# Moving the loads of the kept near-diagonal adjacency blocks to the scalar engine's DMA queue, with per-diagonal completion semaphores, ring-only lane counting, and a new order of the kept rows

A Trainium2 kernel in raw Bass, reviewed for correctness before it was run.

## The reference

~~~python
import numpy as np
import jax
import jax.numpy as jnp
def _softmax(x, axis=-1):
    return jax.nn.softmax(x, axis=axis)
def _gelu(x):
    return jax.nn.gelu(x, approximate=True)
def _silu(x):
    return jax.nn.silu(x)
def _sigmoid(x):
    return jax.nn.sigmoid(x)
def _layernorm(x, axis=-1, eps=1e-05):
    m = jnp.mean(x, axis=axis, keepdims=True)
    v = jnp.var(x, axis=axis, keepdims=True)
    return (x - m) / jnp.sqrt(v + eps)
def _scatter_add(tgt, idx, src, axis=0):
    return tgt.at[idx].add(src)
def _segment_sum(src, seg, n):
    return jax.ops.segment_sum(src, seg, n)
kernel_name = 'mk_adj_resnorm_d1_adj_r2_fc2b85'
def setup_inputs(seed: int=0):
    np.random.seed(seed)
    _w = jnp.asarray
    def _rec_inputs():
        import jax
        import jax.numpy as jnp
        _gk = jax.random.key(seed)
        x = -0.000929 + 1 * jax.random.normal(jax.random.fold_in(_gk, 1), (8192, 128), jnp.float32)
        _a = jax.random.bernoulli(jax.random.fold_in(_gk, 2), 0.000488281, (8192, 8192))
        _a = jnp.logical_or(_a, jnp.eye(8192, dtype=bool))
        _af = _a.astype(jnp.float32)
        _af = _af * jax.random.uniform(jax.random.fold_in(_gk, 3), (8192, 8192), jnp.float32, 0.05, 1)
        adj = _af
        return (x, adj)
    x, adj = _rec_inputs()
    def _L0_gnn_setup():
        import jax, jax.numpy as jnp
        import numpy as np
        N, D = (4096, 128)
        key = jax.random.key(seed)
        k1, k2 = jax.random.split(key)
        h = jax.random.normal(k1, (N, D), dtype=jnp.float32)
        adj = jax.random.uniform(k2, (N, N), dtype=jnp.float32)
        I = jnp.eye(N, dtype=jnp.float32)
        lambda_ = jnp.array(1.0, dtype=jnp.float32)
        return {'h': h, 'adj': adj, 'I': I, 'lambda_': lambda_}
    _L0_gnn_all = _L0_gnn_setup()
    _L0_gnn_in = {k: v for k, v in _L0_gnn_all.items() if k in ('lambda_',)}
    del _L0_gnn_all
    return {'x': x, 'adj': adj, 'L0_gnn_lambda_': _L0_gnn_in['lambda_']}
def reference(x, adj, L0_gnn_lambda_):
    import jax
    import jax.numpy as jnp
    def _L0_gnn_ref(h, adj, I, lambda_):
        import jax, jax.numpy as jnp
        import numpy as np
        N, D = (4096, 128)
        lambda_max = 1.0 + jax.nn.relu(lambda_)
        alpha = (2.0 * lambda_max - 2.0) / lambda_max
        beta = 2.0 / lambda_max
        Ak = alpha * I + beta * adj
        row_sum = Ak.sum(axis=1)
        d_inv_sqrt = jnp.power(row_sum, -0.5)
        d_inv_sqrt = jnp.where(jnp.isinf(d_inv_sqrt), 0.0, d_inv_sqrt)
        A = d_inv_sqrt[:, None] * Ak * d_inv_sqrt[None, :]
        return A @ h
    eye = jnp.eye(8192, dtype=adj.dtype)
    x = _layernorm(x + _L0_gnn_ref(x, adj, eye, L0_gnn_lambda_), axis=-1)
    return x
_drawn_inputs = setup_inputs
def setup_inputs(seed=0):
    import zlib
    import numpy as np
    out = dict(_drawn_inputs(seed))
    spreads = {}
    factors = {}
    for name, (base, spread) in spreads.items():
        noise = np.random.default_rng([zlib.crc32(name.encode()), seed]).standard_normal(out[name].shape)
        drawn = base * np.exp(spread * noise) if base else spread * noise
        out[name] = jnp.asarray(drawn.astype(out[name].dtype))
    for name, factor in factors.items():
        out[name] = (out[name] * factor).astype(out[name].dtype)
    return out
~~~

## The kernel before

This version passed the check below.

~~~python
from contextlib import ExitStack
import concourse.bass as bass
from concourse import mybir
ALU = mybir.AluOpType
ACT = mybir.ActivationFunctionType
AX = mybir.AxisListType
F32 = mybir.dt.float32
P = 128
K = 4
W = P * K
D = 128
EPS = 1e-5
BAND = 3
RING = 6
LANES = 4
BANKS = 4
TURN_LAG = 2
BEFORE_ROW = 2
MIXED = 4
SUMS = 2
def gnn_resnorm(nc, x, adj, lam, out):
    N = x.shape[0]
    NP = N // W
    LAST = NP - 1
    adj_rows = adj.rearrange("c r p f -> (c r p) f")
    x_rows = x.rearrange("(r p k) d -> (r p) (k d)", p=P, k=K)
    out_rows = out.rearrange("(r p k) d -> (r p) (k d)", p=P, k=K)
    class Step:
        def __init__(self, t, before):
            self.t = t
            self.held = [t] + [r for r in range(t - BAND, t) if r >= 0] if t >= 0 else []
            self.pairs = max(0, LAST - (t + 1 + BAND))
            self.tail = LAST - t - self.pairs
            self.again = max(0, t - BAND)
            self.width = 2 if t >= 0 else 1
            if before is None:
                self.load0 = self.ring0 = self.prod0 = self.sum0 = 0
            else:
                self.load0, self.ring0, self.prod0, self.sum0 = before.ends
            w, cols = self.width, self.width - 1
            self.load_tail = self.load0 + w * self.pairs
            self.ring_tail = self.ring0 + w * self.pairs
            self.load_again = self.load_tail + w * self.tail
            self.ring_again = self.ring_tail + cols * self.tail
            self.prod_pairs = self.prod0 + len(self.held)
            self.prod_tail = self.prod_pairs + cols * self.pairs
            self.prod_again = self.prod_tail + cols * self.tail
            self.sum_tail = self.sum0 + w * self.pairs
            self.sum_end = self.sum_tail + w * self.tail
            self.ends = (self.load_again + self.again, self.ring_again + self.again,
                         self.prod_again + self.again, self.sum_end)
            self.after_row = self.again - min(BEFORE_ROW, self.again)
    steps = []
    for t in range(-1, NP):
        steps.append(Step(t, steps[-1] if steps else None))
    final = steps[-1]
    def repeat(eng, count, unroll, body, first=0, apart=0):
        for s in range(first, first + apart):
            body(s, s, 0)
        first, count = first + apart, count - apart
        full = count // unroll
        if full >= 2:
            with eng.Fori(0, full) as i:
                for j in range(unroll):
                    body(i * unroll + (first + j), first + j, i)
        else:
            full = 0
        for s in range(first + full * unroll, first + count):
            body(s, s, 0)
    with ExitStack() as ctx:
        def sb(name, shape):
            return ctx.enter_context(nc.sbuf_tensor(name, shape, F32))
        def ps(name, shape):
            return ctx.enter_context(nc.psum_tensor(name, shape, F32))
        def sem(name):
            return ctx.enter_context(nc.semaphore(name))
        acc = sb("acc", [P, NP * W])
        part = sb("part", [P, NP * W])
        ring = sb("ring", [P, RING * K * W])
        held = sb("held", [P, (BAND + 1) * (BAND + 2) // 2 * K * W])
        block_sum = sb("block_sum", [P, SUMS * W])
        xin = sb("xin", [P, 2, W])
        y = sb("y", [P, 2, W])
        ones = sb("ones", [P, 1])
        neg_half = sb("neg_half", [P, K])
        ident = sb("ident", [P, P])
        lam_sb = sb("lam_sb", [P, 1])
        coef = sb("coef", [P, 8])
        alpha, beta = coef[:, 4:5], coef[:, 3:4]
        rs = sb("rs", [P, 5, K])
        d_all = sb("d_all", [P, NP * K])
        d_sq = sb("d_sq", [P, NP * K])
        own = sb("own", [P, NP * K])
        nbr = sb("nbr", [P, NP * K])
        stats = sb("stats", [P, 2, K, 6])
        mv = sb("mv", [P, 2, K, 2])
        rstd = sb("rstd", [P, 2, K])
        var_eps = sb("var_eps", [P, 2, K])
        shift = sb("shift", [P, 2, K])
        nmean = sb("nmean", [P, 2, K])
        prod = ps("prod", [P, BANKS * 512])
        row_ps = ps("row_ps", [P, 512])
        turned = ps("turned", [P, 2, 512])
        lane = [sem(f"load_lane{j}") for j in range(LANES)]
        ring_free = sem("ring_free")
        summed = sem("summed")
        part_added = sem("part_added")
        multiplied = sem("multiplied")
        gathered = sem("gathered")
        row_summed = sem("row_summed")
        pow_asked = sem("pow_asked")
        pow_done = sem("pow_done")
        y_ready = sem("y_ready")
        x_loaded = [sem(f"x_loaded{j}") for j in range(2)]
        lam_loaded = sem("lam_loaded")
        pool_set = sem("pool_set")
        ident_set = sem("ident_set")
        dve_chain = sem("dve_chain")
        pool_chain = sem("pool_chain")
        scales_ready = sem("scales_ready")
        xe_loaded = [sem(f"xe_loaded{j}") for j in range(2)]
        transposed = sem("transposed")
        nbr_scaled = sem("nbr_scaled")
        own_scaled = sem("own_scaled")
        stats_done = sem("stats_done")
        norm_ready = sem("norm_ready")
        normed = sem("normed")
        stored = [sem(f"stored{j}") for j in range(2)]
        def slot(q):
            return ring[:, bass.ds((q % RING) * (K * W), K * W)]
        def held_slot(r, c):
            d = c - r
            s = d * (d + 1) // 2 + c % (d + 1)
            return held[:, s * K * W:(s + 1) * K * W]
        def adj_block(c, r):
            return adj_rows[bass.ds((c * NP + r) * P, P), :]
        def bank(m):
            return prod[:, bass.ds((m % BANKS) * 512, 512)]
        def sum_buf(e):
            return block_sum[:, bass.ds((e % SUMS) * W, W)]
        def panel(t, r):
            return t[:, bass.ds(r * W, W)]
        def wait_load(eng, base, per, unroll, i, extra=0):
            value = base // LANES + 1 + extra + i * (per * unroll // LANES)
            if not isinstance(value, int) or value > 0:
                eng.wait_ge(lane[base % LANES], value * 16)
        def pair_unroll(w):
            return LANES // w
        def epilogue_rows():
            return final.held + list(range(final.again))
        def result(e):
            return out_buf[:, (e % 2) * W:(e % 2 + 1) * W]
        out_buf = held[:, 0:2 * W]
        own_x = held[:, 2 * W:4 * W]
        mixed = held[:, 4 * W:(4 + MIXED) * W]
        block = ctx.enter_context(nc.Block())
        @block.sync
        def _(sp):
            sp.dma_start(lam_sb[:, :], lam[0:1, 0:1].to_broadcast([P, 1])).then_inc(lam_loaded, 16)
            def load(dst, src, n, per, unroll, i):
                wait_load(sp, n, per, unroll, i, extra=-1)
                sp.dma_start(dst, src).then_inc(lane[n % LANES], 16)
            def load_ring(q, qbase, src, n, per, unroll, i):
                if qbase >= RING:
                    sp.wait_ge(ring_free, q - (RING - 1))
                load(slot(q), src, n, per, unroll, i)
            for st in steps:
                t, w = st.t, st.width
                u = pair_unroll(w)
                def pair(s, base, i):
                    n, q = st.load0 + w * base, st.ring0 + w * s
                    qb = st.ring0 + w * base
                    load_ring(q, qb, adj_block(LAST - s, t + 1), n, w, u, i)
                    if t >= 0:
                        load_ring(q + 1, qb + 1, adj_block(t, s + (t + 1)), n + 1, w, u, i)
                repeat(sp, st.pairs, u, pair, apart=RING if t < 0 else 0)
                for s in range(st.tail):
                    n, q = st.load_tail + w * s, st.ring_tail + s
                    c = LAST - st.pairs - s
                    if t >= 0 and s == 0:
                        sp.wait_ge(multiplied, st.prod_pairs)
                    load(held_slot(t + 1, c), adj_block(c, t + 1), n, 0, 0, 0)
                    if t >= 0:
                        load_ring(q, q, adj_block(t, t + 1 + st.pairs + s), n + 1, 0, 0, 0)
                def again(s, base, i):
                    load_ring(st.ring_again + s, st.ring_again + base, adj_block(t, s),
                              st.load_again + base, 1, LANES, i)
                repeat(sp, st.again, LANES, again)
        @block.tensor
        def _(pe):
            def product(rhs, m, mbase, t):
                if mbase >= BANKS:
                    pe.wait_ge(gathered, m - (BANKS - 1))
                for k in range(K):
                    mm = pe.matmul(bank(m), y[:, t % 2, k * D:(k + 1) * D], rhs[:, k * W:(k + 1) * W],
                                   start=(k == 0), stop=(k == K - 1))
                mm.then_inc(multiplied, 1)
            def row_sums(r, sums):
                pe.wait_ge(part_added, sums)
                for k in range(K):
                    mm = pe.matmul(row_ps[:, k:k + 1], part[:, r * W + k:(r + 1) * W:K], ones[:, :],
                                   start=True, stop=True)
                mm.then_inc(row_summed, 1)
            def turn(e):
                r = epilogue_rows()[e]
                pe.wait_ge(gathered, final.prod0 + e + 1)
                if e == 0:
                    pe.wait_ge(ident_set, 1)
                if e >= 2:
                    pe.wait_ge(nbr_scaled, e - 1)
                for k in range(K):
                    mm = pe.transpose(turned[:, e % 2, k * P:(k + 1) * P],
                                      acc[:, r * W + k:(r + 1) * W:K], ident[:, :])
                mm.then_inc(transposed, 1)
            pe.wait_ge(pool_set, 1)
            for st in steps:
                t, w = st.t, st.width
                u = pair_unroll(w)
                if t >= 0:
                    pe.wait_ge(y_ready, t + 1)
                    for j, r in enumerate(st.held):
                        product(held_slot(r, t), st.prod0 + j, st.prod0 + j, t)
                    def pair(s, base, i):
                        wait_load(pe, st.load0 + w * base + 1, w, u, i)
                        product(slot(st.ring0 + 1 + w * s), st.prod_pairs + s, st.prod_pairs + base, t)
                    repeat(pe, st.pairs, u, pair, apart=BANKS - 1 if t == 0 else 0)
                    for s in range(st.tail):
                        wait_load(pe, st.load_tail + w * s + 1, 0, 0, 0)
                        product(slot(st.ring_tail + s), st.prod_tail + s, st.prod_tail + s, t)
                if t == LAST:
                    break
                def again(s, base, i):
                    wait_load(pe, st.load_again + base, 1, LANES, i)
                    product(slot(st.ring_again + s), st.prod_again + s, st.prod_again + base, t)
                repeat(pe, st.again - st.after_row, LANES, again)
                row_sums(t + 1, st.sum_end)
                repeat(pe, st.after_row, LANES, again, first=st.again - st.after_row)
            for e in range(NP + TURN_LAG):
                if len(final.held) <= e < NP:
                    s = e - len(final.held)
                    wait_load(pe, final.load_again + s, 0, 0, 0)
                    product(slot(final.ring_again + s), final.prod0 + e, final.prod0 + e, LAST)
                if e >= len(final.held):
                    for f in range(e - TURN_LAG if e > len(final.held) else 0, e - TURN_LAG + 1):
                        turn(f)
        @block.vector
        def _(dve):
            link_count = [0]
            def link(ins):
                link_count[0] += 1
                ins.then_inc(dve_chain, 1)
                dve.wait_ge(dve_chain, link_count[0])
            link(nc.vector.memset(ones[:, :], 1.0))
            dve.wait_ge(lam_loaded, 16)
            link(nc.vector.tensor_scalar(coef[:, 0:1], lam_sb[:, :], 0.0, 1.0, ALU.max, ALU.add))
            link(nc.vector.reciprocal(coef[:, 1:2], coef[:, 0:1]))
            link(nc.vector.tensor_scalar(coef[:, 2:3], coef[:, 0:1], 2.0, -2.0, ALU.mult, ALU.add))
            link(nc.vector.tensor_scalar(beta, coef[:, 1:2], 2.0, None, ALU.mult))
            link(nc.vector.tensor_tensor(alpha, coef[:, 2:3], coef[:, 1:2], ALU.mult))
            dve.wait_ge(pool_set, 1)
            def block_sums(src, e, ebase, done=None):
                if ebase >= SUMS:
                    dve.wait_ge(part_added, e - (SUMS - 1))
                nc.vector.tensor_reduce(sum_buf(e), src.rearrange("p (k i) -> p i k", k=K), AX.X,
                                        ALU.add).then_inc(summed, 1)
            def free_slots(sums, count):
                dve.wait_ge(summed, sums)
                dve.sem_inc(ring_free, count)
            def gather(m, r):
                nc.vector.tensor_tensor(panel(acc, r), panel(acc, r), bank(m), ALU.add).then_inc(gathered, 1)
            def scale_x(r):
                dve.wait_ge(row_summed, r + 1)
                link(nc.vector.tensor_scalar(rs[:, 0, :], row_ps[:, 0:K], beta, alpha, ALU.mult, ALU.add))
                link(nc.vector.tensor_scalar(rs[:, 1, :], rs[:, 0, :], 0.0, None, ALU.is_equal))
                nc.vector.tensor_tensor(rs[:, 2, :], rs[:, 0, :], rs[:, 1, :], ALU.add).then_inc(pow_asked, 1)
                link(nc.vector.tensor_scalar(rs[:, 3, :], rs[:, 1, :], -1.0, 1.0, ALU.mult, ALU.add))
                dve.wait_ge(pow_done, r + 1)
                d = d_all[:, r * K:(r + 1) * K]
                link(nc.vector.tensor_tensor(d, rs[:, 4, :], rs[:, 3, :], ALU.mult))
                dve.wait_ge(x_loaded[r % 2], 16 * (r // 2 + 1))
                nc.vector.tensor_tensor(y[:, r % 2, :].rearrange("p (k d) -> p k d", k=K),
                                        xin[:, r % 2, :].rearrange("p (k d) -> p k d", k=K),
                                        d.unsqueeze(2).to_broadcast([P, K, D]), ALU.mult).then_inc(y_ready, 1)
            for st in steps[:-1]:
                t, w = st.t, st.width
                u = pair_unroll(w)
                for j, r in enumerate(st.held):
                    dve.wait_ge(multiplied, st.prod0 + j + 1)
                    gather(st.prod0 + j, r)
                def pair(s, base, i):
                    n, q, e = st.load0 + w * base, st.ring0 + w * s, st.sum0 + w * s
                    eb = st.sum0 + w * base
                    wait_load(dve, n, w, u, i)
                    block_sums(slot(q), e, eb)
                    if t >= 0:
                        wait_load(dve, n + 1, w, u, i)
                        block_sums(slot(q + 1), e + 1, eb + 1)
                        dve.wait_ge(multiplied, st.prod_pairs + s + 1)
                        free_slots(e + 2, 2)
                        gather(st.prod_pairs + s, s + (t + 1))
                    else:
                        free_slots(e + 1, 1)
                repeat(dve, st.pairs, u, pair, apart=SUMS if t < 0 else 0)
                for s in range(st.tail):
                    n, q, e = st.load_tail + w * s, st.ring_tail + s, st.sum_tail + w * s
                    c = LAST - st.pairs - s
                    wait_load(dve, n, 0, 0, 0)
                    block_sums(held_slot(t + 1, c), e, e)
                    if t >= 0:
                        wait_load(dve, n + 1, 0, 0, 0)
                        block_sums(slot(q), e + 1, e + 1)
                        dve.wait_ge(multiplied, st.prod_tail + s + 1)
                        free_slots(e + 2, 1)
                        gather(st.prod_tail + s, t + 1 + st.pairs + s)
                def again(s, base, i):
                    dve.wait_ge(multiplied, st.prod_again + s + 1)
                    dve.sem_inc(ring_free, 1)
                    gather(st.prod_again + s, s)
                repeat(dve, st.again - st.after_row, LANES, again)
                scale_x(t + 1)
                repeat(dve, st.after_row, LANES, again, first=st.again - st.after_row)
            dve.wait_ge(y_ready, NP)
            nc.vector.tensor_scalar(nbr[:, :], d_all[:, :], beta, None, ALU.mult)
            link(nc.vector.tensor_tensor(d_sq[:, :], d_all[:, :], d_all[:, :], ALU.mult))
            nc.vector.tensor_scalar(own[:, :], d_sq[:, :], alpha, 1.0, ALU.mult, ALU.add).then_inc(scales_ready, 1)
            def panel_stats(e):
                b = e % 2
                dve.wait_ge(nbr_scaled, e + 1)
                dve.wait_ge(own_scaled, e + 1)
                if e >= 2:
                    dve.wait_ge(norm_ready, e - 1)
                m = mixed[:, e % MIXED * W:(e % MIXED + 1) * W]
                link(nc.vector.tensor_tensor(m, m, own_x[:, b * W:(b + 1) * W], ALU.add))
                for k in range(K):
                    ins = nc.vector.bn_stats(stats[:, b, k, :], m[:, k * D:(k + 1) * D])
                link(ins)
                for k in range(K):
                    ins = nc.vector.bn_aggr(mv[:, b, k, :], stats[:, b, k, :])
                ins.then_inc(stats_done, 1)
            lag = TURN_LAG + 1
            for e in range(NP + lag):
                if e < NP:
                    dve.wait_ge(multiplied, final.prod0 + e + 1)
                    if e >= len(final.held):
                        dve.sem_inc(ring_free, 1)
                    gather(final.prod0 + e, epilogue_rows()[e])
                if e >= lag:
                    panel_stats(e - lag)
        @block.gpsimd
        def _(pool):
            link_count = [0]
            def link(ins):
                link_count[0] += 1
                ins.then_inc(pool_chain, 1)
                pool.wait_ge(pool_chain, link_count[0])
            nc.gpsimd.memset(part[:, :], 0.0)
            nc.gpsimd.memset(neg_half[:, :], -0.5)
            link(nc.gpsimd.memset(ident[:, :], 0.0))
            nc.gpsimd.affine_select(out=ident[:, :], in_=ident[:, :], compare_op=ALU.not_equal, fill=1.0,
                                    base=0, pattern=[[-1, P]], channel_multiplier=1).then_inc(ident_set, 1)
            nc.gpsimd.memset(acc[:, :], 0.0).then_inc(pool_set, 1)
            pool.wait_ge(pool_set, 1)
            def add_sums(e, ebase, r):
                pool.wait_ge(summed, e + 1)
                if ebase >= 1:
                    pool.wait_ge(part_added, e)
                nc.gpsimd.tensor_tensor(panel(part, r), panel(part, r), sum_buf(e),
                                        ALU.add).then_inc(part_added, 1)
            for st in steps[:-1]:
                t, w = st.t, st.width
                def pair(s, base, i):
                    e = st.sum0 + w * s
                    add_sums(e, st.sum0 + w * base, t + 1)
                    if t >= 0:
                        add_sums(e + 1, st.sum0 + w * base + 1, s + (t + 1))
                repeat(pool, st.pairs + st.tail, 2, pair, apart=1 if t < 0 else 0)
                pool.wait_ge(pow_asked, t + 2)
                nc.gpsimd.tensor_tensor(rs[:, 4, :], rs[:, 2, :], neg_half[:, :], ALU.pow).then_inc(pow_done, 1)
            def norm_scales(e):
                b = e % 2
                pool.wait_ge(stats_done, e + 1)
                if e >= 2:
                    pool.wait_ge(normed, e - 1)
                nc.gpsimd.tensor_scalar(nmean[:, b, :], mv[:, b, :, 0], -1.0, None, ALU.mult)
                link(nc.gpsimd.tensor_scalar(var_eps[:, b, :], mv[:, b, :, 1], EPS, None, ALU.add))
                link(nc.gpsimd.tensor_tensor(rstd[:, b, :], var_eps[:, b, :], neg_half[:, :], ALU.pow))
                nc.gpsimd.tensor_tensor(shift[:, b, :], nmean[:, b, :], rstd[:, b, :],
                                        ALU.mult).then_inc(norm_ready, 1)
            pool.wait_ge(scales_ready, 1)
            pool.wait_ge(multiplied, final.prod_pairs)
            for e in range(NP + 1):
                if e < NP:
                    r, b = epilogue_rows()[e], e % 2
                    pool.wait_ge(xe_loaded[b], 16 * (e // 2 + 1))
                    if e >= 2:
                        pool.wait_ge(stats_done, e - 1)
                    nc.gpsimd.tensor_tensor(
                        own_x[:, b * W:(b + 1) * W].rearrange("p (k d) -> p k d", k=K),
                        xin[:, b, :].rearrange("p (k d) -> p k d", k=K),
                        own[:, r * K:(r + 1) * K].unsqueeze(2).to_broadcast([P, K, D]),
                        ALU.mult).then_inc(own_scaled, 1)
                if e >= 1:
                    norm_scales(e - 1)
        @block.scalar
        def _(act):
            for r in range(NP):
                if r >= 2:
                    act.wait_ge(y_ready, r - 1)
                act.dma_start(xin[:, r % 2, :], x_rows[r * P:(r + 1) * P, :]).then_inc(x_loaded[r % 2], 16)
            def load_x(e):
                r = epilogue_rows()[e]
                if e >= 2:
                    act.wait_ge(own_scaled, e - 1)
                act.dma_start(xin[:, e % 2, :], x_rows[r * P:(r + 1) * P, :]).then_inc(xe_loaded[e % 2], 16)
            act.wait_ge(scales_ready, 1)
            load_x(0)
            act.wait_ge(multiplied, final.prod_pairs)
            for e in range(NP + 2):
                if e + 1 < NP:
                    load_x(e + 1)
                if e < NP:
                    r, b = epilogue_rows()[e], e % 2
                    act.wait_ge(transposed, e + 1)
                    m0 = e % MIXED * W
                    if e >= MIXED:
                        act.wait_ge(stats_done, e - MIXED + 1)
                    for k in range(K):
                        ins = nc.scalar.activation(mixed[:, m0 + k * D:m0 + (k + 1) * D],
                                                   turned[:, b, k * P:(k + 1) * P], ACT.Copy,
                                                   scale=nbr[:, r * K + k:r * K + k + 1])
                    ins.then_inc(nbr_scaled, 1)
                if e >= 2:
                    f, b = e - 2, e % 2
                    m0 = f % MIXED * W
                    act.wait_ge(norm_ready, f + 1)
                    if f >= 2:
                        act.wait_ge(stored[b], 16 * (f // 2))
                    for k in range(K):
                        ins = nc.scalar.activation(result(f)[:, k * D:(k + 1) * D],
                                                   mixed[:, m0 + k * D:m0 + (k + 1) * D], ACT.Identity,
                                                   bias=shift[:, b, k:k + 1], scale=rstd[:, b, k:k + 1])
                    ins.then_inc(normed, 1)
                    r = epilogue_rows()[f]
                    act.wait_ge(normed, f + 1)
                    act.dma_start(out_rows[r * P:(r + 1) * P, :], result(f)).then_inc(stored[b], 16)
            for j in range(2):
                act.wait_ge(stored[j], 16 * (NP // 2))
def kernel(x, adj, L0_gnn_lambda_):
    import numpy as np
    import concourse.bacc as bacc
    from concourse.bass_utils import run_bass_kernel_spmd
    x, adj, lam = np.asarray(x), np.asarray(adj), np.asarray(L0_gnn_lambda_)
    NP = x.shape[0] // W
    blocks = adj.reshape(NP, W, NP, P, K).transpose(2, 0, 3, 4, 1).reshape(NP, NP, P, K * W)
    arrays = {"x_dram": np.ascontiguousarray(x), "adj_dram": np.ascontiguousarray(blocks),
              "lam_dram": np.ascontiguousarray(lam.reshape(1, 1))}
    nc = bacc.Bacc("TRN2", target_bir_lowering=False, num_devices=1)
    args = [nc.dram_tensor(n, a.shape, mybir.dt.from_np(a.dtype), kind="ExternalInput").ap()
            for n, a in arrays.items()]
    out = nc.dram_tensor("out_dram", x.shape, F32, kind="ExternalOutput").ap()
    gnn_resnorm(nc, *args, out)
    r = run_bass_kernel_spmd(nc, [arrays], core_ids=[0])
    return r.results[0]["out_dram"]
~~~

## The change

The sync queue should carry only the streaming ring, so that a wait for a kept slot to come free no longer stalls the stream. The near-diagonal blocks are now loaded from the scalar queue, each as soon as the product that last read its slot has finished. Each diagonal distance has its own semaphore, which counts one load per row. The lane semaphores are indexed by ring position alone, and the kept rows are multiplied oldest first, so the slots needed first are also freed first.

~~~diff
--- before.py
+++ after.py
@@ -27,29 +27,26 @@
     out_rows = out.rearrange("(r p k) d -> (r p) (k d)", p=P, k=K)
     class Step:
         def __init__(self, t, before):
             self.t = t
-            self.held = [t] + [r for r in range(t - BAND, t) if r >= 0] if t >= 0 else []
+            self.held = [r for r in range(t - BAND, t + 1) if r >= 0] if t >= 0 else []
             self.pairs = max(0, LAST - (t + 1 + BAND))
             self.tail = LAST - t - self.pairs
             self.again = max(0, t - BAND)
             self.width = 2 if t >= 0 else 1
             if before is None:
-                self.load0 = self.ring0 = self.prod0 = self.sum0 = 0
+                self.ring0 = self.prod0 = self.sum0 = 0
             else:
-                self.load0, self.ring0, self.prod0, self.sum0 = before.ends
+                self.ring0, self.prod0, self.sum0 = before.ends
             w, cols = self.width, self.width - 1
-            self.load_tail = self.load0 + w * self.pairs
             self.ring_tail = self.ring0 + w * self.pairs
-            self.load_again = self.load_tail + w * self.tail
             self.ring_again = self.ring_tail + cols * self.tail
             self.prod_pairs = self.prod0 + len(self.held)
             self.prod_tail = self.prod_pairs + cols * self.pairs
             self.prod_again = self.prod_tail + cols * self.tail
             self.sum_tail = self.sum0 + w * self.pairs
             self.sum_end = self.sum_tail + w * self.tail
-            self.ends = (self.load_again + self.again, self.ring_again + self.again,
-                         self.prod_again + self.again, self.sum_end)
+            self.ends = (self.ring_again + self.again, self.prod_again + self.again, self.sum_end)
             self.after_row = self.again - min(BEFORE_ROW, self.again)
     steps = []
     for t in range(-1, NP):
         steps.append(Step(t, steps[-1] if steps else None))
@@ -100,9 +97,10 @@
         nmean = sb("nmean", [P, 2, K])
         prod = ps("prod", [P, BANKS * 512])
         row_ps = ps("row_ps", [P, 512])
         turned = ps("turned", [P, 2, 512])
-        lane = [sem(f"load_lane{j}") for j in range(LANES)]
+        lane = [sem(f"ring_lane{j}") for j in range(LANES)]
+        held_loaded = [sem(f"held_loaded{d}") for d in range(BAND + 1)]
         ring_free = sem("ring_free")
         summed = sem("summed")
         part_added = sem("part_added")
         multiplied = sem("multiplied")
@@ -143,8 +141,10 @@
         def wait_load(eng, base, per, unroll, i, extra=0):
             value = base // LANES + 1 + extra + i * (per * unroll // LANES)
             if not isinstance(value, int) or value > 0:
                 eng.wait_ge(lane[base % LANES], value * 16)
+        def wait_held(eng, r, c):
+            eng.wait_ge(held_loaded[c - r], 16 * (r + 1))
         def pair_unroll(w):
             return LANES // w
         def epilogue_rows():
             return final.held + list(range(final.again))
@@ -156,36 +156,27 @@
         block = ctx.enter_context(nc.Block())
         @block.sync
         def _(sp):
             sp.dma_start(lam_sb[:, :], lam[0:1, 0:1].to_broadcast([P, 1])).then_inc(lam_loaded, 16)
-            def load(dst, src, n, per, unroll, i):
-                wait_load(sp, n, per, unroll, i, extra=-1)
-                sp.dma_start(dst, src).then_inc(lane[n % LANES], 16)
-            def load_ring(q, qbase, src, n, per, unroll, i):
+            def load(q, qbase, src, per, unroll, i):
                 if qbase >= RING:
                     sp.wait_ge(ring_free, q - (RING - 1))
-                load(slot(q), src, n, per, unroll, i)
+                wait_load(sp, qbase, per, unroll, i, extra=-1)
+                sp.dma_start(slot(q), src).then_inc(lane[qbase % LANES], 16)
             for st in steps:
                 t, w = st.t, st.width
                 u = pair_unroll(w)
                 def pair(s, base, i):
-                    n, q = st.load0 + w * base, st.ring0 + w * s
-                    qb = st.ring0 + w * base
-                    load_ring(q, qb, adj_block(LAST - s, t + 1), n, w, u, i)
+                    q, qb = st.ring0 + w * s, st.ring0 + w * base
+                    load(q, qb, adj_block(LAST - s, t + 1), w, u, i)
                     if t >= 0:
-                        load_ring(q + 1, qb + 1, adj_block(t, s + (t + 1)), n + 1, w, u, i)
+                        load(q + 1, qb + 1, adj_block(t, s + (t + 1)), w, u, i)
                 repeat(sp, st.pairs, u, pair, apart=RING if t < 0 else 0)
-                for s in range(st.tail):
-                    n, q = st.load_tail + w * s, st.ring_tail + s
-                    c = LAST - st.pairs - s
-                    if t >= 0 and s == 0:
-                        sp.wait_ge(multiplied, st.prod_pairs)
-                    load(held_slot(t + 1, c), adj_block(c, t + 1), n, 0, 0, 0)
-                    if t >= 0:
-                        load_ring(q, q, adj_block(t, t + 1 + st.pairs + s), n + 1, 0, 0, 0)
+                if t >= 0:
+                    for s in range(st.tail):
+                        load(st.ring_tail + s, st.ring_tail + s, adj_block(t, t + 1 + st.pairs + s), 0, 0, 0)
                 def again(s, base, i):
-                    load_ring(st.ring_again + s, st.ring_again + base, adj_block(t, s),
-                              st.load_again + base, 1, LANES, i)
+                    load(st.ring_again + s, st.ring_again + base, adj_block(t, s), 1, LANES, i)
                 repeat(sp, st.again, LANES, again)
         @block.tensor
         def _(pe):
             def product(rhs, m, mbase, t):
@@ -220,26 +211,26 @@
                     pe.wait_ge(y_ready, t + 1)
                     for j, r in enumerate(st.held):
                         product(held_slot(r, t), st.prod0 + j, st.prod0 + j, t)
                     def pair(s, base, i):
-                        wait_load(pe, st.load0 + w * base + 1, w, u, i)
+                        wait_load(pe, st.ring0 + w * base + 1, w, u, i)
                         product(slot(st.ring0 + 1 + w * s), st.prod_pairs + s, st.prod_pairs + base, t)
                     repeat(pe, st.pairs, u, pair, apart=BANKS - 1 if t == 0 else 0)
                     for s in range(st.tail):
-                        wait_load(pe, st.load_tail + w * s + 1, 0, 0, 0)
+                        wait_load(pe, st.ring_tail + s, 0, 0, 0)
                         product(slot(st.ring_tail + s), st.prod_tail + s, st.prod_tail + s, t)
                 if t == LAST:
                     break
                 def again(s, base, i):
-                    wait_load(pe, st.load_again + base, 1, LANES, i)
+                    wait_load(pe, st.ring_again + base, 1, LANES, i)
                     product(slot(st.ring_again + s), st.prod_again + s, st.prod_again + base, t)
                 repeat(pe, st.again - st.after_row, LANES, again)
                 row_sums(t + 1, st.sum_end)
                 repeat(pe, st.after_row, LANES, again, first=st.again - st.after_row)
             for e in range(NP + TURN_LAG):
                 if len(final.held) <= e < NP:
                     s = e - len(final.held)
-                    wait_load(pe, final.load_again + s, 0, 0, 0)
+                    wait_load(pe, final.ring_again + s, 0, 0, 0)
                     product(slot(final.ring_again + s), final.prod0 + e, final.prod0 + e, LAST)
                 if e >= len(final.held):
                     for f in range(e - TURN_LAG if e > len(final.held) else 0, e - TURN_LAG + 1):
                         turn(f)
@@ -287,28 +278,27 @@
                 for j, r in enumerate(st.held):
                     dve.wait_ge(multiplied, st.prod0 + j + 1)
                     gather(st.prod0 + j, r)
                 def pair(s, base, i):
-                    n, q, e = st.load0 + w * base, st.ring0 + w * s, st.sum0 + w * s
-                    eb = st.sum0 + w * base
-                    wait_load(dve, n, w, u, i)
+                    q, e = st.ring0 + w * s, st.sum0 + w * s
+                    qb, eb = st.ring0 + w * base, st.sum0 + w * base
+                    wait_load(dve, qb, w, u, i)
                     block_sums(slot(q), e, eb)
                     if t >= 0:
-                        wait_load(dve, n + 1, w, u, i)
+                        wait_load(dve, qb + 1, w, u, i)
                         block_sums(slot(q + 1), e + 1, eb + 1)
                         dve.wait_ge(multiplied, st.prod_pairs + s + 1)
                         free_slots(e + 2, 2)
                         gather(st.prod_pairs + s, s + (t + 1))
                     else:
                         free_slots(e + 1, 1)
                 repeat(dve, st.pairs, u, pair, apart=SUMS if t < 0 else 0)
                 for s in range(st.tail):
-                    n, q, e = st.load_tail + w * s, st.ring_tail + s, st.sum_tail + w * s
-                    c = LAST - st.pairs - s
-                    wait_load(dve, n, 0, 0, 0)
+                    q, e, c = st.ring_tail + s, st.sum_tail + w * s, LAST - st.pairs - s
+                    wait_held(dve, t + 1, c)
                     block_sums(held_slot(t + 1, c), e, e)
                     if t >= 0:
-                        wait_load(dve, n + 1, 0, 0, 0)
+                        wait_load(dve, q, 0, 0, 0)
                         block_sums(slot(q), e + 1, e + 1)
                         dve.wait_ge(multiplied, st.prod_tail + s + 1)
                         free_slots(e + 2, 1)
                         gather(st.prod_tail + s, t + 1 + st.pairs + s)
@@ -402,9 +392,16 @@
                 if e >= 1:
                     norm_scales(e - 1)
         @block.scalar
         def _(act):
-            for r in range(NP):
+            for st in steps[:-1]:
+                t, r = st.t, st.t + 1
+                for s in range(st.tail):
+                    c = LAST - st.pairs - s
+                    d = c - r
+                    if t >= d:
+                        act.wait_ge(multiplied, st.prod0 + st.held.index(t - d) + 1)
+                    act.dma_start(held_slot(r, c), adj_block(c, r)).then_inc(held_loaded[d], 16)
                 if r >= 2:
                     act.wait_ge(y_ready, r - 1)
                 act.dma_start(xin[:, r % 2, :], x_rows[r * P:(r + 1) * P, :]).then_inc(x_loaded[r % 2], 16)
             def load_x(e):
~~~

## The check

The check is the build for the chip, then a run in the instruction-level simulator with its race detector on. The run must end, and the outputs must be finite and agree with the reference within bounds. The ways it can end:

A. it passes
B. a data race: two accesses to the same memory (SBUF, PSUM or DRAM) that nothing orders, a PSUM bank conflict among them
C. a semaphore race: a wait that different increments can meet, or an increment or clear that is not ordered with a wait and can change what the wait sees
D. deadlock or hang: instructions wait on each other for ever, whether the build finds the cycle, the simulator stops, or the run times out
E. NaN or inf turns up in an output or on the way
F. wrong values: finite, but they differ from the reference by more than the check allows
G. a read of memory that was never written or still holds another tile's data, or an access out of bounds
H. the build refuses the kernel: no space, an operand or instruction that the hardware rules do not allow, or a check of the builder such as low-precision accumulation
I. the chip stops the program with an error

## The review, before the run

Sizes: `N=8192` gives `NP=16`, `LAST=15`. Step -1 has 12 pairs and a tail of 4. Step 0 has 11 pairs and a tail of 4. The tail stays 4 through step 11, then is 3, 2, 1.

**Ring lanes.** Load `q` goes to `lane[q % 4]` and consumers wait for `16*(q//4+1)`. In loops `per*unroll` is 4, so `i` adds exactly one round. In `load`, `wait_load(sp, qbase, per, unroll, i, extra=-1)` holds load `q` until load `q-4` has landed, so each lane has one DMA in flight. The offsets in the tail (`st.ring_tail + s`) and in `again` match on SP, PE and DVE. Safe.

**Ring reuse.** `ring_free` gains 12 in step -1, then 2 per pair, 1 per tail column and 1 per `again`. This equals the loads, and `q-(RING-1)` is right. Safe.

**Reuse of kept slots.** Slot `d(d+1)/2 + c%(d+1)` is reused after `d+1` rows. For row `t+1` at distance `d`, the old tenant is block `(t-d, t)`. ACT waits for `st.prod0 + st.held.index(t - d) + 1`, which is that product. PE reached it through `y_ready`, which follows every row sum up to row `t`, so the DVE read of the old tenant is ordered as well. When `t < d` the slot is fresh. No data overlap found.

**PE reads of kept blocks.** There is no direct load wait. The path is `wait_held`, `summed`, `part_added`, `row_summed`, `y_ready`. It is sound only if `wait_held` is sound.

**`held_loaded[d]`.** This deserves the least trust. DVE waits for `16 * (r + 1)`, which identifies load `r` only if load `r+1` on the same semaphore cannot be issued before load `r` has landed. The sole guard in ACT is `if t >= d:`. It protects slot reuse and serialises the semaphore only as a side effect.

ACT's opening stream is as follows:
- Step -1 issues (0,3), (0,2), (0,1), (0,0) with no wait, then x panel 0, also with no wait because `r < 2`.
- Step 0 issues (1,4) at d=3, (1,3) at d=2 and (1,2) at d=1. The tests 0>=3, 0>=2 and 0>=1 are all false, so none of them waits.
- Only (1,1) at d=0 waits on `multiplied`.

So `held_loaded[3]`, `[2]` and `[1]` each have two DMAs in flight. The first wait, `wait_held(dve, 0, 3)`, asks for 16, and parts of both DMAs' increments can supply it. The Trainium skill's DMA page says that a DMA's 16 is up to 16 separate engine completions, that DMAs of one issuing engine do not complete in FIFO order, and that two in-flight DMAs sharing a semaphore can let an earlier wait pass too soon.

The overlap continues. At t=1, (2,5) at d=3 and (2,4) at d=2 are issued while row 1's loads may be in flight. At t=2, (3,6) at d=3 overlaps row 2's load. From `t >= d` on, the `multiplied` wait implies that DVE consumed row `t`'s load, so later trips are serial.

Every other DMA semaphore is kept to one transfer: the lanes by `extra=-1`, `x_loaded` by `y_ready`, `xe_loaded` by `own_scaled`, `stored` by its own wait. The old kept loads had the lane wait too, and the change dropped it. Values would probably be right in simulation, since DVE reaches this wait after 12 ring blocks. The ordering is still unproved, and a race detector reports that.

**Deadlock.** Kept loads for row `t+1` wait on products of step `t`, whose x panel and kept blocks ACT issued earlier. SP no longer waits on `multiplied`. No cycle.

**Epilogue.** `epilogue_rows()` is now 12, 13, 14, 15, 0..11, and PE, DVE, Pool and ACT all use it. The buffers that alias `held` wait for `final.prod_pairs`. Safe.

**PSUM, numerics, space.** Bank waits are unchanged, the order in which each sum is added is unchanged, there are four more semaphores, and SBUF is unchanged.

A 11%, B 6%, C 78%, D 2%, E 0.5%, F 1%, G 0.5%, H 0.5%, I 0.5%.

Forecast: C

## The result

The version failed with a semaphore race.

~~~text
SemaphoreRace: DVE (I-4532) waits for semaphore $107 held_loaded3 >= 16, which can be met by Activation (I-8063) (incremented it to 16) and also by Activation (I-8068) (incremented it to 32): on hardware the wait may pass after either.
~~~

## The repair

A later version passed the same check. Against the failing version:

~~~diff
--- before.py
+++ after.py
@@ -143,7 +143,7 @@
             if not isinstance(value, int) or value > 0:
                 eng.wait_ge(lane[base % LANES], value * 16)
         def wait_held(eng, r, c):
-            eng.wait_ge(held_loaded[c - r], 16 * (r + 1))
+            eng.wait_ge(held_loaded[c - r], (r + 1) * 16)
         def pair_unroll(w):
             return LANES // w
         def epilogue_rows():
@@ -400,6 +400,8 @@
                     d = c - r
                     if t >= d:
                         act.wait_ge(multiplied, st.prod0 + st.held.index(t - d) + 1)
+                    if r >= 1:
+                        wait_held(act, r - 1, r - 1 + d)
                     act.dma_start(held_slot(r, c), adj_block(c, r)).then_inc(held_loaded[d], 16)
                 if r >= 2:
                     act.wait_ge(y_ready, r - 1)
~~~

## Which parts matter

Each of these was run through the same check:

- only the part of the repair at lines 146 to 146 (from `eng.wait_ge(held_loaded[c - r], 16 * (r + 1))`) of the failing version: failed with a semaphore race, as before
- only the part of the repair at lines 403 to 403 (from `act.dma_start(held_slot(r, c), adj_block(c, r)).then_inc(held_loaded[d`) of the failing version: passed the check

## Why

**The fault.** All loads of kept blocks at one distance `d` count on one semaphore: `act.dma_start(held_slot(r, c), adj_block(c, r)).then_inc(held_loaded[d], 16)`. The vector engine identifies load `r` by a total: `eng.wait_ge(held_loaded[c - r], 16 * (r + 1))`. That total means load `r` only if load `r+1` cannot start before load `r` has landed. The guard placed directly before the load was `if t >= d:`, with a wait on `multiplied`. That guard asks whether the slot is free.

**How the message comes about.** With `NP = 16`, step -1 has 12 pairs, so `c` runs 3, 2, 1, 0 for row 0. The scalar queue issues (0,3), (0,2), (0,1), (0,0). For `t = -1`, `t >= d` is never true, so none of these waits. Panel 0 of `x` follows with no wait, because `r >= 2` is false. Step 0 has 11 pairs, so its first load is (1,4), again at distance 3. The test is `0 >= 3`, so it does not wait either.

(1,4) is therefore the fifth DMA after (0,3), with nothing between that waits. The tool's numbers agree: I-8063 raises `held_loaded3` to 16 and I-8068 raises it to 32. The wait for 16 on that semaphore occurs once, as `wait_held(dve, 0, 3)`. Both DMAs may be in flight while it waits, so increments from either can supply the 16.

**How far it reaches.** Distance 0 is guarded from its second load on. Distance 1 is exposed for `t = 0`, distance 2 for `t = 0, 1`, and distance 3 for `t = 0, 1, 2`. From `t >= d` on, the awaited product is one that PE issues only after `y_ready` for row `t`. That row's scaling needed the sums of its kept blocks, so load `t` had been consumed. The old version had held each lane to one load with `wait_load(sp, n, per, unroll, i, extra=-1)`. The change kept that wait for the ring and gave the kept loads no counterpart.

**The repair.** The lines that matter are `if r >= 1:` and `wait_held(act, r - 1, r - 1 + d)`. Before load `r`, the scalar engine now waits until `held_loaded[d]` reaches `16 * r`. At that point only loads 0 to `r-1` have been issued, with `16 * r` increments among them, so the wait needs all of them. Load `r+1` can then add nothing until load `r` is complete, and the vector engine's total has one meaning. This is a cure, because it enforces the order that the count relied on. For `t >= d` the new wait repeats what was already implied.

It adds no cycle: the scalar engine waits for a DMA that it issued itself earlier. Alone, this part passed the check.

The change from `16 * (r + 1)` to `(r + 1) * 16` gives the same number. Alone it failed as before, so it has nothing to do with the fault.

**Not settled.** The tool's message names one race; the exposed trips at distances 1 and 2, and the later ones at distance 3, follow from the code and are not run separately. No run shows a wrong value. Guarding only the trips with `t < d` should also be enough (not run).

## On a chip

It could do harm on a chip: the Trainium skill's page "DMA: Bandwidth & Descriptors" says that a DMA's 16 is the sum of engine completions that finish independently, and reports stale partitions on trn2 when two DMAs in flight shared a semaphore. Here `block_sums` could then read a kept slot that has only partly landed and give wrong row sums, and PE's use of the block has no other load wait. No run above shows how often, and the vector engine reaches this wait only after 12 ring blocks, which should make an early pass there unlikely (not run on a chip).

## The review in hindsight

The review named the fault and the letter. The deciding step was to list the scalar engine's opening DMAs in order with the guard worked out for each: "The tests 0>=3, 0>=2 and 0>=1 are all false, so none of them waits." From that it named the wait the tool reported, `wait_held(dve, 0, 3)` asking for 16, and the load (1,4) that can also meet it.

It also separated the two jobs of the guard: slot reuse, which it covers, and serialising the semaphore, which it covers only once `t >= d`. Comparing with the other DMA semaphores, each held to one transfer at a time, showed what the change had dropped. It likewise found the trips that remain exposed at `t=1` and `t=2`. No real flaw in the path to the verdict.

## What to carry to other kernels

When loads move to another queue with their own semaphores, check for each semaphore with a wait that counts DMA `r` but not DMA `r+1` that DMA `r+1` cannot be issued before DMA `r` has landed; otherwise DMA `r+1` can help to meet that total, which then does not show that DMA `r` has landed. A wait that protects reuse of a buffer does not do this on the first trips, when the buffer is fresh and the guard is off, so list those first trips with numbers. Waiting on the previous transfer's total before issuing the next one passed the check here.
